# A change to a kernel

A Trainium2 kernel in raw Bass. Each change is traced through the code before it is run; then its result is given, and at the end why.

## The inputs

The reference program's inputs, by name, type and shape:

~~~text
x: float32 [4, 750, 128]
L0_tok_Wl: float32 [124, 128]
L0_tok_bl: float32 [124]
L0_tok_bias: float32 [128]
L0_tok_Wc: float32 [512, 128, 31]
L0_tok_bc: float32 [512]
L0_tok_W2: float32 [128, 512]
L0_tok_b2: float32 [128]
L0_attn_W_qkv: float32 [128, 192]
L0_attn_W_out: float32 [64, 128]
L0_attn_b_out: float32 [128]
L0_ffn_Wa: float32 [3, 160, 160]
L0_ffn_ba: float32 [3, 160]
L0_ffn_Ws: float32 [3, 160, 160]
L0_ffn_bs: float32 [3, 160]
L1_attn_k: float32 [8, 128, 60, 60]
L1_attn_v: float32 [8, 128, 60, 60]
L1_attn_w_qkvs: float32 [128, 128]
L1_attn_fc_w: float32 [128, 128]
L1_attn_fc_b: float32 [128]
L1_attn_gamma: float32 [128]
L1_attn_beta: float32 [128]
L1_ffn_router_w: float32 [64, 128]
L1_ffn_bias: float32 [64]
L1_ffn_shared_w_gate: float32 [2, 64, 128]
L1_ffn_shared_w_up: float32 [2, 64, 128]
L1_ffn_shared_w_down: float32 [2, 128, 64]
L1_ffn_w_gate: float32 [64, 64, 128]
L1_ffn_w_up: float32 [64, 64, 128]
L1_ffn_w_down: float32 [64, 128, 64]
~~~

## The kernel

This version passes the check below. Parts that the changes do not touch are left out, as marked.

~~~python
from contextlib import ExitStack, contextmanager
import numpy as np
import concourse.bass as bass
from concourse import mybir
F32 = mybir.dt.float32
F16 = mybir.dt.float16
ALU = mybir.AluOpType
ACT = mybir.ActivationFunctionType
AX = mybir.AxisListType.X
B, T_IN, C = 4, 750, 128
HEADS, TAPS = 4, 31
HID = 512
MC = HID // 128
T = T_IN - TAPS + 1
P = 120
# ... lines 16 to 18 left out
WT = 96
WIN = WT + TAPS - 1
ROW = HEADS * WIN
NW = 8
GW = 4
TP = NW * WT
KEYS = 7200
KW = 128
KT = KEYS // KW
TAIL = KEYS - KT * KW
CH = 4 * KW
NCH = KEYS // CH
TILES = KT + 1
CHUNKS = NCH + 1
MAXIMA = NCH * R + 1
E, FF, TOPK = 64, 64, 6
CAP = int(B * T * TOPK * 2.0 / E)
PAIRS = E // 2
NSEQ = PAIRS + 1
MT = 480
NMC = B * T // MT
ALLP = (PAIRS + 1) * NMC
SETS = 3
ASETS = 4
GSETS = 4
GATED = [[n for n in range(1, NSEQ) if n % GSETS == u] for u in range(GSETS)]
EPS = 1e-5
SELU_SCALE = 1.0507009873554804934193349852946
SELU_ALPHA = 1.6732632423543772848170429916717
W_SCALE = 256.0
X_SCALE = 16.0
A_SCALE = 4.0
NWP = 6
EV, OD = (TAPS + 1) // 2, TAPS // 2
XP = TP // 2
WPIECE = 2 * (EV // 2) * 128
DOWN, ATTN, MIX, MAX = "down", "attn", "mix", "max"
MIX_SPAN, ATTN_SPAN = (1, 43), (3, 48)
ATTN_STEPS = ([("stats", 0), ("norm", 0), ("transpose", 0), ("query", 0), ("value", 0), ("score", 0), ("turn", 0)]
              + [x for r in range(R - 1) for x in (("score", r + 1), ("weigh", r), ("turn", r + 1))]
              + [("weigh", R - 1), ("stats", 1), ("norm", 1), ("stats", 2), ("norm", 2), ("transpose", 1),
                 ("query", 1)])
MIX_STEPS = ([("logits", 0), ("logits", 1), ("taps", 0), ("taps", 1)]
             + [x for j in range(NW) for x in (("band", j), ("apply", j))] + [("split", 0)])
MIX_ALONE = ([("logits", 0), ("logits", 1), ("taps", 0), ("taps", 1), ("high", 0), ("low", 0), ("band", 0)]
             + [x for j in range(NW - 1) for x in (("band", j + 1), ("apply", j))]
# ... lines 65 to 71 stand in the diff
    first = [at for at in range(QUARTERS) if at % 12 in (1, 2, 3, 5, 6, 9, 10)]
    if b == B - 2:
        return list(zip(first, range(len(first))))
    if b != B - 1:
        return []
    times = sorted(list(range(QUARTERS - 2)) + [at for at in range(QUARTERS - 2) if at % 12 in (2, 6, 10)])
    return list(zip(times, range(len(first), R * NCH + 1)))
def max_slot(n):
    last = dict((k, at) for at, k in max_steps(B - 1))
    return 3 if last.get(n, 0) >= 6 and (n % 2 or n == R * NCH) else 2
def slot_before(n):
    return max([k for k in range(n) if max_slot(k) == max_slot(n)], default=None)
def side_steps(b):
    down = [(DOWN, b - 1, "h", k) for k in range(2)] if b else []
    attn = [(ATTN, b - 1, *x) for x in ATTN_STEPS] if b else []
    mix = [(MIX, b + 1, *x) for x in MIX_STEPS] if b + 1 < B else []
    steps = [(at, (MIX, 0, *x)) for at, x in WEIGHTS_AT.items()] if b == 0 else []
    if b == B - 1:
        steps.append((QUARTERS - 2, (MAX, 0, "shift", 0)))
    for row, (first, last) in ((mix, MIX_SPAN), (down + attn, ATTN_SPAN)):
        times = [LONG.get(x[2:], 1) for x in row]
        steps += [(first + sum(times[:n]) * (last - first) // sum(times), x) for n, x in enumerate(row)]
    return sorted(steps, key=lambda x: x[0])
def layer_order(b):
    steps = side_steps(b)
    for i in range(QUARTERS):
        yield i // 12, i // 4 % 3, i % 4, [n for at, n in max_steps(b) if at == i], [x for at, x in steps if at == i]
def shared_turns():
    turns, left, read = {}, {}, {"act_read": 0, "dve_read": 0}
    steps = [(MIX, 0, *x) for x in MIX_ALONE]
    for b in range(B + 1):
        for x in steps + [(DOWN, B - 1, "h", k) for k in range(2)] * (b == B):
            kind, at, what, k = x
            if what not in ("logits", "band", "apply", "h"):
                continue
            bank = 5 if kind == DOWN and at == B - 1 else 3
            if kind == MIX and at == 0:
                bank = ((1, 2) if what == "band" else (3, 0))[k % 2]
            reader = "act_read" if what == "band" else "dve_read"
# ... lines 111 to 116 left out
PAIR_S = {x: n + 1 for n, x in enumerate([("transpose", 0), ("value", 0)] + [("score", r) for r in range(R)]
                                         + [("transpose", 1)])}
PAIR_T = {x: n + 1 for n, x in enumerate([("query", 0)] + [x for r in range(R) for x in (("turn", r), ("weigh", r))]
# ... lines 120 to 123 left out
POST_STEPS = [("pe", "turn", 0, 1, 0), ("act", "turn", 0, 2, 3), ("pe", "turn", 1, 2, 3), ("act", "turn", 1, 3, 6),
              ("pe", "fc", 0, 3, 6), ("dve", "fc", 0, 4, 9), ("pe", "fc", 1, 4, 9), ("dve", "fc", 1, 5, 12),
              ("dve", "sum", 0, 6, 14), ("dve", "sum", 1, 7, 16), ("dve", "stats", 0, 8, 18), ("dve", "stats", 1, 9, 20),
              ("dve", "stats", 2, 10, 22), ("act", "norm", 0, 12, 25), ("act", "norm", 1, 13, 27),
              ("dve", "gamma", 0, 14, 29), ("dve", "gamma", 1, 15, 31), ("dve", "beta", 0, 16, 34),
              ("dve", "beta", 1, 17, 36), ("dve", "add", 0, 18, 38), ("dve", "add", 1, 19, 40),
              ("dve", "stats", 3, 20, 42), ("dve", "stats", 4, 21, 44), ("dve", "stats", 5, 22, 46),
              ("act", "norm", 2, 24, 49), ("act", "norm", 3, 25, 51), ("pe", "x", 0, 26, 53), ("act", "x", 0, 27, 56),
# ... lines 132 to 139 left out
END_STEPS = [("dve", "sum", 0, 0, 45), ("dve", "sum", 1, 0, 46), ("dve", "stats", 0, 0, 47), ("dve", "stats", 1, 0, 48),
             ("dve", "stats", 2, 0, 49), ("act", "norm", 0, 0, 51), ("act", "norm", 1, 0, 52), ("dve", "add", 0, 0, 53),
             ("dve", "add", 1, 0, 54), ("dve", "stats", 3, 0, 55), ("dve", "stats", 4, 0, 56),
             ("dve", "stats", 5, 1, 0), ("act", "norm", 2, 1, 4), ("act", "norm", 3, 1, 5), ("pe", "x", 0, 1, 7),
# ... lines 144 to 146 left out
SOLO_STEPS = ([("dve", "stats", 0, 1), ("dve", "stats", 1, 2), ("dve", "stats", 2, 2), ("act", "norm", 0, 4),
               ("act", "norm", 1, 5)]
              + [x for n, what in enumerate(("x", "query", "value")) for k in range(2)
# ... lines 150 to 174 left out
USE = {x: n + 1 for n, x in enumerate(beside(None, "pe"))}
# ... lines 176 to 179 left out
DONE = {x: n + 1 for n, x in enumerate(ITEMS)}
TURN = {x: n for n, x in enumerate(x for x in ITEMS if x[1] != "tail")}
# ... lines 182 to 191 left out
        before = self.base + self.n - first * per
# ... lines 193 to 213 left out
def tower(nc, d, out):
    ctx = ExitStack()
    with ctx:
        def sb(name, shape, dt=F32):
            return ctx.enter_context(nc.sbuf_tensor(name, shape, dt))
# ... lines 219 to 224 left out
        ident = sb("ident", [128, 128])
        ones = sb("ones", [128, 128])
        ones16 = sb("ones16", [128, 128], F16)
        causal = sb("causal", [P, P])
        before = sb("before", [P, P], F16)
        bc_sb = sb("bc_sb", [128, MC])
        tokb = sb("tokb", [128, 1])
        w2_sb = sb("w2_sb", [128, MC, C])
        rows = sb("rows", [P, 6, C])
        rw_sb = sb("rw_sb", [128, E])
        rb_sb = sb("rb_sb", [P, E])
# ... lines 236 to 241 left out
        stats = sb("stats", [P, R, 6])
# ... lines 243 to 284 left out
        taps = [gates32[0:WT, n * ROW:n * ROW + GW * HEADS * TAPS].rearrange("p (a k) -> p a k", k=TAPS) for n in range(2)]
        band = [gates32[0:WT, n * ROW:(n + 1) * ROW] for n in range(2)]
        xsum = gates32[:, 2 * ROW:2 * ROW + XP]
        region_c = Region(sb("region_c", [128, REGION_C]), REGION_C)
        wq_sb = region_c.take(128)[0:64]
        wk_sb = region_c.take(128)[0:64]
        wv_sb = region_c.take(128)[0:64]
        wo_sb = region_c.take(128)[0:64]
        w1_sb = region_c.take(128)
        fc_sb = region_c.take(128)
        region_c.at = 0
        xn = region_c.take(R, C)[0:P]
        yT = region_c.take(T)
        qg = region_c.take(T)
        v0 = region_c.take(R, C)[0:P]
        pr = region_c.take(T)[0:P]
        prT = region_c.take(T)[0:P]
        at_c = region_c.at
        region_c.at = 0
        wc_f = [region_c.take(WPIECE) for _ in range(2)]
        region_c.at = 0
        p_hi = [region_c.take(T, dtype=F16) for _ in range(2)]
        p_lo = [region_c.take(T, dtype=F16) for _ in range(2)]
        region_c.at = at_c
        even_sb = region_c.take(HALF + 1)
        z_even = region_c.take(HALF)
        z_odd = region_c.take(HALF)
        zn = region_c.take(HALF)
        bandT = [gates32[0:WIN, 2 * ROW:2 * ROW + HEADS * WT]]
        wq_sb = region_c.take(128)[0:64]
        wk_sb = region_c.take(128)[0:64]
        wv_sb = region_c.take(128)[0:64]
        wo_sb = region_c.take(128)[0:64]
        w1_sb = region_c.take(128)
        fc_sb = region_c.take(128)
        keys_at = region_c.at - 6 * 128
        ytmp = region_c.take(TP)
        xt = ytmp
        mask = region_c.take(2, TAPS)[0:WT]
        wmx = region_c.take(GW * HEADS)[0:WT]
        wsum = region_c.take(GW * HEADS)[0:WT]
        wrs = region_c.take(GW * HEADS)[0:WT]
# ... lines 327 to 332 stand in the diff
        xw += [region_k.take(C)[0:WIN] for _ in range(NBAND - 2)]
        assert region_k.at <= region_k.words
        region_c.at = keys_at
        kf = [region_c.take(CH) for _ in range(2)]
        region_c.at = keys_at + CH
        k16 = region_c.take(CH, dtype=F16)
        region_c.at = keys_at + 2 * CH
        vf = [region_c.take(CH) for _ in range(2)]
        kf_tail = region_c.take(TAIL)
        vf_tail = region_c.take(TAIL)
        region_c.at += -region_c.at % 8
        vt = [region_c.take(2, CH, dtype=F16) for _ in range(2)]
        vt_tail = region_c.take(2, KW, dtype=F16)
        k16 = [k16, vt[1][:, 0]]
        region_c.at = keys_at
        wf = [region_c.take(NSEQ * 128 // NWP) for _ in range(2)]
        region_c.at = 2 * T
        xnT = region_c.take(T)
        probs = region_c.take(R, E + 2)[0:P]
        rep = region_c.take(R, E + 2)[0:P]
        slot = rep
        top8 = region_c.take(R, 8)[0:P]
        top6 = region_c.take(R, 8)[0:P]
        msk = region_c.take(R, E, dtype=F16)[0:P]
        y0 = region_c.take(R, C)[0:P]
        gate2 = y0[:, :, 0:E]
        gate_t = region_c.take(T)[0:E]
        router_end = region_c.at
        shift = [region_c.take(R, P, dtype=F16)[0:P] for _ in range(2)]
        mxk = region_c.take(R, CHUNKS)[0:P]
        assert region_c.at <= keys_at
        region_c.at = 3 * T
        xn_l = region_c.take(R, C)[0:P]
        v0_l = region_c.take(R, C)[0:P]
        pr_l = region_c.take(T)[0:P]
        assert region_c.at <= router_end
        prT_l = xn_l.rearrange("p r c -> p (r c)")[:, 0:T]
        yT_l, qg_l = (gates32[:, n * T:(n + 1) * T] for n in range(2))
        region_c.at = 0
        region_k.at = KSET
        out_cm = region_k.take(MT)
        sg = [region_k.take(MT) for _ in range(SETS)]
        ac = [region_k.take(MT) for _ in range(ASETS)]
        a_hi = [region_k.take(MT, dtype=F16) for _ in range(ASETS)]
        a_lo = [region_k.take(MT, dtype=F16) for _ in range(ASETS)]
        fin = region_k.take(MT // P, C)[0:P]
        region_c.at = 0
# ... lines 380 to 386 stand in the diff
            s_full s_free t_full t_free nmax_ready norm_done var_ready rstd_ready q_hi_done q_done
            post_full post_free k16_in k16_ready first_ps first_free klo_ready v_split mx_ps mx_free shift_ready
            st_ps p_hi_ready exp_sum lo_ready pv_done acc_free rden_ready wf_done
            shifted_logits logits_exp msk_ready gates_ready gate_turned gates_out
            gate_ps up_ps up_free silu_done a_ready a_hi_ready a_lo_ready down_done
            out_cm_ready out_ps fin_ready fin_out""".split()
        s = {n: sem(n) for n in names}
        s_written = [sem(f"band_written{u}") for u in range(2)]
        s_wc = [sem(f"wc_in{u}") for u in range(2)]
        s_band = [sem(f"band_in{u}") for u in range(NBAND)]
        s_kf = [sem(f"kf_in{u}") for u in range(2)]
        s_vf = [sem(f"vf_in{u}") for u in range(2)]
        s_wf = [sem(f"wf_in{u}") for u in range(2)]
        s_tail = sem("tail_in")
        s_gt = [sem(f"gates_in{u}") for u in range(GSETS)]
        s_vt = [sem(f"v_turned{u}") for u in range(2)]
        s_vt_tail = sem("v_tail_turned")
        def bank(n, parts=128):
            return ps[0:parts, n]
        def two(n, parts=128):
            return ps[0:parts, n:n + 2, 0:HALF]
        def halves(ap):
            return ap.rearrange("p (a b) -> p a b", a=2)
        def band_taps(i):
            return bass.AP(tensor=band_dram.tensor, offset=i * ROW,
                           ap=[[NW * ROW + 1, WT], [WIN, GW * HEADS], [1, TAPS]])
        def taps_of(n):
            piece = wc_f[n % 2].rearrange("p (t c) -> p t c", c=128)
            return piece[:, 0:8], piece[:, 8:16]
        def product_bank(b, m, p):
            return (MC * b + m + p) % 2
        def attn_banks(b):
            return 4
        def band_buffer(b, j):
            if b == 0:
                return (j + 2) % NBAND, j // NBAND + 1
            return j % 2, 1 + NW // 2 * (b - 1) + j // 2 + 1
        def post_bank(b):
# ... lines 425 to 434 stand in the diff
        MIX_IN = 16 * (len(mix_loads) + 2)
        CONST_IN = 16 * (len(const_loads) + len(row_loads) + 1)
        block = ctx.enter_context(nc.Block())
        @block.sync
        def _(sp):
            sp.dma_start(xt, d["xT"][0]).then_inc(s["x_in"], 16)
            sp.dma_start(wl_sb[:], d["WlT"]).then_inc(s["mix_in"], 16)
            sp.dma_start(bl_sb, d["bl"].partition_broadcast(WT)).then_inc(s["mix_in"], 16)
            for dst, name in mix_loads:
                sp.dma_start(dst[:], d[name]).then_inc(s["mix_in"], 16)
# ... lines 445 to 471 stand in the diff
                sp.wait_ge(s["v_split"], DONE[b, c])
                sp.dma_start_transpose(v_hi[b % 2][:, 4 * c:4 * c + 4, 0:C], vt[u][:, 0]).then_inc(s_vt[u], 16)
                sp.dma_start_transpose(v_lo[b % 2][:, 4 * c:4 * c + 4, :], vt[u][:, 1]).then_inc(s_vt[u], 16)
            def turn_tail(b):
                sp.wait_ge(s["v_split"], DONE[b, "tail"])
                sp.dma_start_transpose(v_hi[b % 2][:, KT:KT + 1, 0:C], vt_tail[:, 0]).then_inc(s_vt_tail, 16)
                sp.dma_start_transpose(v_lo[b % 2][:, KT:KT + 1, :], vt_tail[:, 1]).then_inc(s_vt_tail, 16)
            turns = list(TURN)
            def turn_of(n):
                b, c = turns[n]
                if n == 0:
                    sp.wait_ge(s["prod_full"], 3 * MC * B - 1)
                if (b, c) == (1, 0):
                    sp.wait_ge(s["shared_full"], len(SHARED))
                turn(b, c)
                if c == 0:
                    turn_tail(b)
            for b, c in ITEMS:
                if c == "tail":
                    if b:
                        sp.wait_ge(s["klo_ready"], 2 + DONE[b - 1, "tail"])
                        sp.wait_ge(s["v_split"], DONE[b - 1, "tail"])
                    sp.dma_start(kf_tail, d["k"][b, :, KT * KW:]).then_inc(s_tail, 16)
                    sp.dma_start(vf_tail, d["v"][b, :, KT * KW:]).then_inc(s_tail, 16)
                    continue
                n = TURN[b, c]
                u, at = n % 2, slice(c * CH, (c + 1) * CH)
                if n >= 2:
                    sp.wait_ge(s["klo_ready"], 2 + DONE[turns[n - 2]])
                elif n == 0:
                    sp.wait_ge(s["k16_ready"], NCH)
                else:
                    sp.wait_ge(s["first_ps"], R * NCH + 1)
                sp.dma_start(kf[u], d["k"][b, :, at]).then_inc(s_kf[u], 16)
                if n >= 2:
                    sp.wait_ge(s["v_split"], DONE[turns[n - 2]])
                sp.dma_start(vf[u], d["v"][b, :, at]).then_inc(s_vf[u], 16)
                if n >= 2:
# ... lines 510 to 519 left out
            def spread(c, n):
                u = n % GSETS
                if c or n > GSETS:
                    sp.wait_ge(s["gated_ready"], PAIRS * c + n - GSETS if n > GSETS
# ... lines 524 to 542 left out
        def _(pool):
# ... lines 544 to 548 left out
            g.memset(xsum, 0.0).then_inc(s["zero_ready"], 1)
# ... lines 550 to 555 left out
            g.memset(ones[:], 1.0).then_inc(s["ones_ready"], 1)
            pool.wait_ge(s["mix_in"], MIX_IN)
            pool.dma_start(wc_f[0], d["WcT"][0]).then_inc(s_wc[0], 16)
            own = Order(pool, s["pool_own"])
# ... lines 560 to 594 left out
            pool.wait_ge(s["wprod_ps"], 1)
# ... lines 596 to 598 left out
            for b in range(1, B):
                work = [(at + 0.25, "power", 3 * (b - 1) + x[3] + 1) for at, x in side_steps(b) if x[2] == "stats"]
# ... lines 601 to 624 left out
            def split(b, c):
# ... lines 626 to 629 left out
                pool.wait_ge(s["ones_ready"], 1)
# ... lines 631 to 642 left out
            for b, c in ITEMS:
# ... lines 644 to 663 left out
                if b >= 2:
                    tiles = [t for e, what, k, t, _ in POST_STEPS if (e, what) == ("dve", "stats") and k % 3 == 2]
                    for n, t in enumerate(tiles):
# ... lines 667 to 681 left out
            for n in range(ALLP):
                low_part(n, n % SETS)
                for k in range(2):
                    if (POST, B - 1, "stats", 3 * k + 2) in beside(B, "dve", pair=n):
                        power_of_variance(3 * B + 2 * (B - 1) + k + 1)
        @block.scalar
        def _(act):
            a = nc.scalar
            act.wait_ge(s["ones_ready"], 1)
            a.activation(warm[:], ones[:, 0:1], ACT.Exp).then_inc(s["warm_done"], 1)
            act.wait_ge(s["zero_ready"], 1)
            for n in range(2):
                act.dma_start(band_dram.rearrange("p i (a n) -> p i a n", a=2)[:, :, n],
                              xsum[0:WT, 0:ROW // 2].unsqueeze(1).broadcast_to((WT, NW, ROW // 2))
                              ).then_inc(s["zero_out"], 16)
            def mix(b, what, k):
                if what == "logits":
                    act.wait_ge(s["shifted"], 2 * b + k + 1)
                    a.activation(taps[k], taps[k], ACT.Exp).then_inc(s["exp_done"], 1)
                elif what == "taps":
                    act.wait_ge(s["zero_out"], 32)
                    act.wait_ge(s["w_ready"], 2 * b + k + 1)
                    act.dma_start(band_taps(GW * k), taps[k]).then_inc(s_written[k], 16)
                elif what == "band":
                    turn, bk = shared(b, what, k)
                    act.wait_ge(s["shared_full"], turn)
                    a.activation(bandT[k % 2 * (b == 0)], bank(bk, WIN)[:, 0:HEADS * WT], ACT.Copy
                                 ).then_inc(s["act_read"], 1)
                elif what == "split":
                    act.wait_ge(s["y_mixed"], b + 1)
                    y = ytmp.rearrange("p (n two) -> p n two", two=2)
                    for n, src in enumerate((y[:, :, 0], y[:, :, 1], xsum)):
# ... lines 714 to 728 left out
            def normalise(dst, src, n, rs=range(R)):
                act.wait_ge(s["rstd_ready"], n)
                for r in rs:
                    last = a.activation(dst[:, r, :], src[:, r, :], ACT.Identity, bias=nbias[:, r:r + 1],
# ... lines 733 to 735 left out
            def attn(b, what, k):
                bk = attn_banks(b)
                if what == "norm":
# ... lines 739 to 770 left out
            def weight_products():
                act.wait_ge(s["wprod_ps"], 1)
                for n, (dst, scale) in enumerate(((g0, 64 ** -0.5), (m0, 1.0), (g1, C ** -0.5), (m1, 1.0))):
                    last = a.activation(dst[:], bank(6)[:, 128 * n:128 * (n + 1)], ACT.Copy, scale=scale)
                last.then_inc(s["wprod_sb"], 1)
            for b in range(B):
                for m, p, quarter, early, steps in layer_order(b):
                    if (b, m, p, quarter) == (0, 1, 0, 0):
                        weight_products()
                    if quarter == 3:
# ... lines 781 to 797 left out
            def solo(b, what, k):
                half = slice(k * HALF, (k + 1) * HALF)
                n1 = min(k + 1, 4) * P if k < 4 else HALF
                if what == "norm":
# ... lines 802 to 832 left out
            def end(b, what, k):
                half = slice(k * HALF, (k + 1) * HALF)
                if what == "norm":
# ... lines 836 to 843 left out
            def post(b, what, k):
                bk = post_bank(b)
                half = slice(k * HALF, (k + 1) * HALF)
                if what == "norm":
# ... lines 848 to 914 left out
        def _(dve):
            v = nc.vector
            own = Order(dve, s["dve_own"])
            dve.wait_ge(s["mix_in"], MIX_IN)
            def mix(b, what, k):
                if what == "logits":
                    turn, bk = shared(b, what, k)
                    dve.wait_ge(s["shared_full"], turn)
                    n = GW * HEADS * TAPS
                    own.link(v.tensor_tensor(taps[k].rearrange("p (j h) k -> p j (h k)", j=GW),
# ... lines 925 to 927 left out
                    edge = taps[k][:, 0:HEADS] if k == 0 else taps[k][:, (GW - 1) * HEADS:]
                    own.link(v.tensor_tensor(edge, edge, mask[:, k:k + 1, :].broadcast_to((WT, HEADS, TAPS)),
                                             ALU.add))
                    own.link(v.tensor_reduce(wmx, taps[k], AX, ALU.max))
                    v.tensor_tensor(taps[k], taps[k], wmx.unsqueeze(2).broadcast_to((WT, GW * HEADS, TAPS)),
                                    ALU.subtract).then_inc(s["shifted"], 1)
                    dve.wait_ge(s["shifted"], 2 * b + k + 1)
                elif what == "taps":
                    dve.wait_ge(s["exp_done"], 2 * b + k + 1)
                    own.link(v.tensor_reduce(wsum, taps[k], AX, ALU.add))
                    own.link(v.reciprocal(wrs, wsum))
                    v.tensor_tensor(taps[k], taps[k], wrs.unsqueeze(2).broadcast_to((WT, GW * HEADS, TAPS)),
                                    ALU.mult).then_inc(s["w_ready"], 1)
                elif what == "apply":
                    turn, bk = shared(b, what, k)
                    dve.wait_ge(s["shared_full"], turn)
                    own.link(v.tensor_scalar(ytmp[:, k * WT:(k + 1) * WT], bank(bk)[:, 0:WT], tokb[:], None, ALU.add))
                    dve.sem_inc(s["dve_read"], 1)
                elif what == "split":
# ... lines 947 to 952 left out
                    for n, src in enumerate((y[:, :, 0], y[:, :, 1], xsum)):
# ... lines 954 to 956 left out
                elif what == "low":
                    dve.wait_ge(s["wc_hi_ready"], k + 1)
                    e, o = taps_of(k)
                    for p, src in enumerate((e, o[:, 0:8 - k % 2])):
# ... lines 961 to 975 left out
            def selu(b, m, odd, z):
                n = 2 * (MC * b + m) + odd
                bias = bc_sb[:, m:m + 1]
# ... lines 979 to 1004 left out
            def down(b, k):
                turn, bk = shared(b, "h", k, DOWN)
                dve.wait_ge(s["shared_full"], turn)
                own.link(v.tensor_tensor(h[:, b * R + 3 * k:b * R + 3 * k + 3, :],
                                         bank(bk, P)[:, 0:3 * C].rearrange("p (r c) -> p r c", c=C),
                                         rows[:, 0:1, :].broadcast_to((P, 3, C)), ALU.add))
                dve.sem_inc(s["dve_read"], 1)
            def statistics(src, n, parts=range(3)):
                for part in parts:
                    if part < 2:
                        for r in range(3 * part, 3 * part + 3):
                            last = v.bn_stats(stats[:, r, :], src[:, r, :])
# ... lines 1017 to 1022 left out
                    for r in range(R):
                        last = v.bn_aggr(mv[:, r, :], stats[:, r, :])
                    last.then_inc(s["var_ready"], 1)
                    dve.wait_ge(s["var_ready"], n)
            def attn(b, what, k):
                bk = attn_banks(b)
                x = h[:, b * R:(b + 1) * R, :]
                if (what, k) == ("stats", 0):
# ... lines 1031 to 1036 left out
                elif what == "score":
                    dve.wait_ge(s["s_full"], NS * b + PAIR_S[what, k])
                    diag = bank(bk + k // 3, P)[:, (k % 3) * P:(k % 3 + 1) * P]
                    own.link(v.tensor_tensor(diag, diag, causal[:], ALU.add))
# ... lines 1041 to 1043 left out
                    own.link(last)
                    own.link(v.tensor_reduce(nm[:, k:k + 1], mx2[:, 0:1 + k // 3], AX, ALU.max, negate=True))
                    dve.sem_inc(s["nmax_ready"], 1)
                elif what == "weigh":
                    own.link(v.tensor_reduce(den[:, k:k + 1], sums[:, k, 0:1 + k // 3], AX, ALU.add))
                    own.link(v.reciprocal(rden[:, k:k + 1], den[:, k:k + 1]))
                    dve.wait_ge(s["t_full"], NT * b + PAIR_T[what, k])
                    own.link(v.scalar_tensor_tensor(out=x[:, k, :], in0=bank(bk + 2, P)[:, 0:C],
                                                    scalar=rden[:, k:k + 1], in1=x[:, k, :],
                                                    op0=ALU.mult, op1=ALU.add))
                    dve.sem_inc(s["t_free"], 1)
                elif (what, k) == ("stats", 1):
                    own.link(v.tensor_tensor(x, x, rows[:, 1:2, :].broadcast_to((P, R, C)), ALU.add))
                    statistics(x, 3 * b + 2)
                elif (what, k) == ("stats", 2):
                    dve.wait_ge(s["norm_done"], 3 * b + 2)
                    own.link(v.tensor_tensor(x, x, xn, ALU.add))
                    statistics(x, 3 * b + 3)
                elif (what, k) == ("query", 1):
                    dve.wait_ge(s["q_hi_done"], b + 1)
                    own.link(v.tensor_tensor(halves(q_lo[:, b, :]), two(bk + 2), halves(q_hi[:, b, :]), ALU.subtract))
                    dve.sem_inc(s["t_free"], 1)
                    dve.sem_inc(s["q_done"], 1)
            def shifts(b):
                if b:
                    dve.wait_ge(s["mx_free"], 1 + MAXIMA * b)
                own.link(v.tensor_reduce(nm[:], mxk if b else mx0[:], AX, ALU.max, negate=True))
                v.tensor_tensor(shift[b % 2] if b else shift0[:], ident[0:P, 0:P].unsqueeze(1).broadcast_to((P, R, P)),
                                nm[:].unsqueeze(2).broadcast_to((P, R, P)), ALU.mult).then_inc(s["shift_ready"], 1)
            def first_maximum(n):
                dve.wait_ge(s["first_ps"], n + 1)
                if n == R * NCH:
                    v.tensor_reduce(mx0[:, :, 0], bank(3, P)[:, 0:R * TAIL].rearrange("p (r k) -> p r k", r=R), AX, ALU.max
                                    ).then_inc(s["first_free"], 1)
                    dve.wait_ge(s["first_free"], n + 1)
                    return
                dst = mx0[:, n % R, n // R + 1:n // R + 2]
                v.tensor_reduce(dst, bank(max_slot(n), P), AX, ALU.max).then_inc(s["first_free"], 1)
# ... lines 1082 to 1090 stand in the diff
                        product_done(b, m, p)
                    for n in early[1:]:
                        first_maximum(n)
                    for kind, at, what, k in steps:
                        if kind == MIX:
                            mix(at, what, k)
                        if kind == ATTN:
                            attn(at, what, k)
                        if kind == DOWN:
                            down(at, k)
                        if what == "shift":
                            shifts(0)
            def low_part(b, t, u, parts=KW):
                dve.wait_ge(s["exp_sum"], TILES * b + t + 1)
                v.tensor_tensor(halves(p_lo[u][0:parts]), two(2 * u, parts), halves(p_hi[u][0:parts]),
                                ALU.subtract).then_inc(s["lo_ready"], 1)
            def maximum_of(b, c, r):
                dve.wait_ge(s["mx_ps"], MAXIMA * (b - 1) + 1 + R * c + r + 1)
                v.tensor_reduce(mxk[:, r, c + 1:c + 2], bank(4, P), AX, ALU.max).then_inc(s["mx_free"], 1)
            def prepare(b, c, part):
                maximum_of(b, c, (0, 2, 3, 5)[part])
            def prepare_second(b, c, part):
                if part % 2 == 0:
                    maximum_of(b, c, (1, None, 4)[part])
            def prepare_tail(b):
                dve.wait_ge(s["mx_ps"], MAXIMA * (b - 1) + 1)
                v.tensor_reduce(mxk[:, :, 0], bank(4, P)[:, 0:R * TAIL].rearrange("p (r k) -> p r k", r=R),
                                AX, ALU.max).then_inc(s["mx_free"], 1)
            def step(kind, b, what, k):
                {SOLO: solo, END: end, POST: post}[kind](b, what, k)
            def solo(b, what, k):
                x = h[:, b * R:(b + 1) * R, :]
                if what == "stats":
                    statistics(x, 3 * b + 1, (k,))
                elif what == "score":
                    dve.wait_ge(s["post_full"], USE[SOLO, b, what, k])
                    n1 = (k + 1 if k < 4 else k - 2) * P
                    diag = bank(5, P)[:, n1 - P:n1]
                    own.link(v.tensor_tensor(diag, diag, causal[:], ALU.add))
# ... lines 1130 to 1143 left out
            def end(b, what, k):
                x, y = h[:, b * R:(b + 1) * R, :], xres[:, b * R:(b + 1) * R, :]
                xh, yh = (z[:, 3 * (k % 2):3 * (k % 2) + 3, :] for z in (x, y))
                if what == "sum":
                    own.link(v.tensor_tensor(xh, xh, rows[:, 1:2, :].broadcast_to((P, 3, C)), ALU.add))
                elif what == "stats":
# ... lines 1150 to 1159 left out
            def post(b, what, k):
# ... lines 1161 to 1169 left out
                elif what == "sum":
                    own.link(v.tensor_tensor(xh, xh, rows[:, 2:3, :].broadcast_to((P, 3, C)), ALU.add))
                elif what == "stats":
                    statistics(x if k < 3 else y, 3 * B + 2 * b + k // 3 + 1, (k % 3,))
                elif what in ("gamma", "beta"):
                    dve.wait_ge(s["norm_done"], 3 * B + 2 * b + 1)
                    n = 3 if what == "gamma" else 4
                    own.link(v.tensor_tensor(xh, xh, rows[:, n:n + 1, :].broadcast_to((P, 3, C)),
# ... lines 1178 to 1184 left out
                elif what == "logits":
                    dve.wait_ge(s["post_full"], USE[POST, b, what, k])
                    logits = bank(bk, P)[:, 0:R * E].rearrange("p (r e) -> p r e", e=E)
                    own.link(v.tensor_tensor(probs[:, :, 0:E], logits, rb_sb[:].unsqueeze(1).broadcast_to((P, R, E)),
# ... lines 1189 to 1268 left out
            def product(n, u, m, w, turn):
# ... lines 1270 to 1272 left out
                v.scalar_tensor_tensor(out=gated, in0=gated, scalar=A_SCALE / X_SCALE ** 2, in1=gt[w],
                                       op0=ALU.mult, op1=ALU.mult).then_inc(s["gated_ready"], 1)
                dve.wait_ge(s["silu_done"], n + 1)
                dve.wait_ge(s["gated_ready"], m)
                dve.wait_ge(s["down_done"], n + 1)
                v.tensor_tensor(ac[n % ASETS], sg[u], gated, ALU.mult).then_inc(s["a_ready"], 1)
                dve.wait_ge(s["a_ready"], n + 1)
                dve.sem_inc(s["up_free"], 1)
            def shared_product(n, u):
                dve.wait_ge(s["silu_done"], n + 1)
                dve.wait_ge(s["up_ps"], n + 1)
                dve.wait_ge(s["down_done"], n + 1)
                own.link(v.scalar_tensor_tensor(out=ac[n % ASETS], in0=sg[u], scalar=A_SCALE * 0.5 / X_SCALE,
                                                in1=bank(2 * u + 1)[:, 0:MT], op0=ALU.mult, op1=ALU.mult))
                dve.sem_inc(s["up_free"], 1)
                dve.sem_inc(s["a_ready"], 1)
            def chunk_done(c):
                dve.wait_ge(s["out_ps"], c + 1)
                dve.wait_ge(s["fin_out"], 16 * (c + 1))
                own.link(v.tensor_tensor(fin, bank(turn_bank(c), P).rearrange("p (r c) -> p r c", c=C),
                                         h[:, c * (MT // P):(c + 1) * (MT // P), :], ALU.add))
                dve.sem_inc(s["fin_ready"], 1)
            for n in range(ALLP):
                c, m = n // NSEQ, n % NSEQ
                if m == 0:
                    shared_product(n, n % SETS)
                else:
                    product(n, n % SETS, PAIRS * c + m, m % GSETS, len(GATED[m % GSETS]) * c + GATED[m % GSETS].index(m) + 1)
                if c and m == (6 if c < 3 else 8):
                    chunk_done(c - 1)
                for x in beside(B, "dve", pair=n):
                    step(*x)
            chunk_done(NMC - 1)
        @block.tensor
        def _(pe):
            mm = nc.tensor.matmul
            def mix(b, what, k):
                if (MIX, b, what, k) not in SHARED:
                    return
                _, bk, left, _ = SHARED[MIX, b, what, k]
                if what == "logits":
# ... lines 1314 to 1320 stand in the diff
                    pe.wait_ge(s[left[0]], left[1])
                if what == "logits":
                    for j in range(GW):
                        o = bank(bk, WT)[:, j * HEADS * TAPS:(j + 1) * HEADS * TAPS]
                        last = mm(o, xt[:, (GW * k + j) * WT:(GW * k + j + 1) * WT], wl_sb, start=True, stop=True)
                elif what == "band":
                    for g in range(HEADS):
                        last = nc.tensor.transpose(bank(bk, WIN)[:, g * WT:(g + 1) * WT],
# ... lines 1329 to 1334 stand in the diff
                last.then_inc(s["shared_full"], 1)
            def down(b, k):
                pe.wait_ge(s["z_ready"], 2 * MC * (b + 1))
                _, bk, left, _ = SHARED[DOWN, b, "h", k]
                if left:
                    pe.wait_ge(s[left[0]], left[1])
                for r in range(3):
                    t = (3 * k + r) * P
                    for m in range(MC):
                        last = mm(bank(bk, P)[:, r * C:(r + 1) * C], zz[:, m, t:t + P], w2_sb[:, m, :],
                                  start=(m == 0), stop=(m == MC - 1))
                last.then_inc(s["shared_full"], 1)
            def attn(b, what, k):
                bk = attn_banks(b)
                if what in ("stats", "norm"):
                    return
                if (what, k) in PAIR_S:
                    full = s["s_full"]
                    if NS * b + PAIR_S[what, k] > 1:
                        pe.wait_ge(s["s_free"], NS * b + PAIR_S[what, k] - 1)
                else:
                    full = s["t_full"]
                    if NT * b + PAIR_T[what, k] > 1:
                        pe.wait_ge(s["t_free"], NT * b + PAIR_T[what, k] - 1)
                if what == "transpose":
                    pe.wait_ge(s["norm_done"], 3 * b + 1 + 2 * k)
                    src = xn if k == 0 else xres[:, b * R:(b + 1) * R, :]
                    for r in range(R):
                        last = nc.tensor.transpose(bank(bk + r // 3)[:, (r % 3) * P:(r % 3 + 1) * P], src[:, r, :],
                                                   ident[0:P, 0:P])
                elif what == "query":
                    pe.wait_ge(s["s_free"], NS * b + PAIR_S["transpose", k])
                    for u in range(2):
                        last = mm(bank(bk + 2 + u)[:, 0:HALF], (g0, g1)[k][:], yT[:, u * HALF:(u + 1) * HALF],
                                  start=True, stop=True)
                elif what == "value":
                    for r in range(R):
                        last = mm(bank(bk + r // 3, P)[:, (r % 3) * C:(r % 3 + 1) * C], yT[:, r * P:(r + 1) * P],
# ... lines 1373 to 1381 left out
                elif what == "turn":
                    pe.wait_ge(s["s_free"], NS * b + PAIR_S["score", k])
                    for t in range(k + 1):
                        last = nc.tensor.transpose(bank(bk + 2 + t // 3, P)[:, (t % 3) * P:(t % 3 + 1) * P],
                                                   pr[:, t * P:(t + 1) * P], ident[0:P, 0:P])
# ... lines 1387 to 1408 left out
            def conv(b, m, p, quarter, early):
                n = (EV, OD, EV)[p]
                if quarter == 0:
# ... lines 1412 to 1420 left out
                if b == 0 and p == 0 and quarter == 2:
# ... lines 1422 to 1426 left out
                for j in range(4 * quarter, min(4 * quarter + 4, n)):
# ... lines 1428 to 1433 left out
                if quarter == 3:
# ... lines 1435 to 1437 left out
            pe.wait_ge(s["mix_in"], MIX_IN)
            pe.wait_ge(s["ones_ready"], 1)
            for what, k in MIX_ALONE:
                mix(0, what, k)
            def weight_products():
                pe.wait_ge(s["const_in"], CONST_IN)
                mm(bank(6)[:, 0:128], wq_sb, wk_sb, start=True, stop=True)
                mm(bank(6)[:, 128:256], wv_sb, wo_sb, start=True, stop=True)
                mm(bank(6)[:, 256:384], w1_sb, w1_sb, start=True, stop=True)
                mm(bank(6)[:, 384:512], w1_sb, fc_sb, start=True, stop=True).then_inc(s["wprod_ps"], 1)
            for b in range(B):
                for m, p, quarter, early, steps in layer_order(b):
                    conv(b, m, p, quarter, early)
                    if (b, m, p, quarter) == (0, 1, 0, 0):
                        weight_products()
                    if b == 0 and (m, p, quarter) == (MC - 1, 2, 3):
                        pe.wait_ge(s["wprod_sb"], 1)
# ... lines 1455 to 1463 left out
            def solo(b, what, k):
# ... lines 1465 to 1468 left out
                if what == "x":
                    pe.wait_ge(s["norm_done"], 3 * b + 1)
                    for r in range(3):
                        last = nc.tensor.transpose(bank(5)[:, r * P:(r + 1) * P], xn_l[:, 3 * k + r, :],
                                                   ident[0:P, 0:P])
# ... lines 1474 to 1483 left out
                elif what in ("front", "turn"):
                    first = 3 if what == "turn" and k >= 4 else 0
                    for t in range(first, 3 if what == "front" else k + 1):
                        last = nc.tensor.transpose(bank(5, P)[:, (t - first) * P:(t - first + 1) * P],
                                                   pr_l[:, t * P:(t + 1) * P], ident[0:P, 0:P])
# ... lines 1489 to 1493 left out
            def end(b, what, k):
# ... lines 1495 to 1498 left out
                if what == "x":
                    pe.wait_ge(s["norm_done"], 3 * b + 3)
                    for r in range(3):
                        last = nc.tensor.transpose(bank(5)[:, r * P:(r + 1) * P], xres[:, b * R + 3 * k + r, :],
                                                   ident[0:P, 0:P])
# ... lines 1504 to 1506 left out
            def post(b, what, k):
# ... lines 1508 to 1511 left out
                if what == "turn":
                    pe.wait_ge(s["acc_free"], 2 * (b + 1))
                    for r in range(3):
                        last = nc.tensor.transpose(bank(bk)[:, r * P:(r + 1) * P], y0[:, 3 * k + r, :],
                                                   ident[0:P, 0:P])
# ... lines 1517 to 1520 left out
                elif what == "x":
                    pe.wait_ge(s["norm_done"], 3 * B + 2 * b + 2)
                    for r in range(3):
                        last = nc.tensor.transpose(bank(bk)[:, r * P:(r + 1) * P], xres[:, b * R + 3 * k + r, :],
                                                   ident[0:P, 0:P])
# ... lines 1526 to 1537 left out
                elif what == "gates":
                    pe.wait_ge(s["gates_ready"], b + 1)
                    for r in range(3):
                        last = nc.tensor.transpose(bank(bk, E)[:, r * P:(r + 1) * P], gate2[:, 3 * k + r, :],
                                                   ident[0:P, 0:P])
# ... lines 1543 to 1647 left out
            def up(n):
# ... lines 1649 to 1652 left out
                for k, (wh, wl) in enumerate(((wg_hi, wg_lo), (wu_hi, wu_lo))):
# ... lines 1654 to 1668 left out
            def chunk_done(c):
                pe.wait_ge(s["out_cm_ready"], c + 1)
                for r in range(MT // P):
                    last = nc.tensor.transpose(bank(turn_bank(c), P)[:, r * C:(r + 1) * C], out_cm[:, r * P:(r + 1) * P],
                                               ident[:])
# ... lines 1674 to 1711 left out
def _laid_out(i):
# ... lines 1713 to 1717 left out
    d = {
        "xT": f([xp[b, LEFT:LEFT + TP].T for b in range(B)]),
        "xw": f([xp[b, WT * j:WT * j + WIN] for b in range(B) for j in range(NW)]),
        "WlT": f(np.asarray(i["L0_tok_Wl"]).T),
        "bl": f(i["L0_tok_bl"]).reshape(-1),
        "tok_bias": f(i["L0_tok_bias"]).reshape(-1, 1),
        "WcT": _pieces(np.asarray(i["L0_tok_Wc"])),
        "bc": f(np.asarray(i["L0_tok_bc"]).reshape(MC, 128).T),
        "W2T": f(np.asarray(i["L0_tok_W2"]).T.reshape(MC, 128, C).transpose(1, 0, 2)),
# ... lines 1727 to 1731 left out
        "W1": f(i["L1_attn_w_qkvs"]),
        "fcT": f(np.asarray(i["L1_attn_fc_w"]).T),
# ... lines 1734 to 1737 left out
        "rb": f(i["L1_ffn_bias"]).reshape(1, -1),
    }
    qkv = np.asarray(i["L0_attn_W_qkv"])
    for n, name in enumerate(("WqT", "WkT", "WvT")):
# ... lines 1742 to 1744 left out
    def projection(shared, experts):
        return pieces(np.concatenate([np.asarray(shared), np.asarray(experts)]).reshape(NSEQ * 128, C).T)
# ... lines 1747 to 1755 left out
    d["mask"] = f(np.stack([m[:, 0, 0], m[:, 1, GW - 1]], axis=1))
    d["ident"] = np.eye(128, dtype=np.float32)
    d["causal"] = np.triu(np.full((P, P), -1e30, np.float32), 1)
# ... lines 1759 to 1773 left out
~~~

## The check

Each version is built for the chip and then run in the instruction-level simulator with its race detector on. The run must end, and the outputs must be finite and agree with the reference within bounds. A version can fail by a data race, a semaphore race, a deadlock, NaN or inf, wrong values, a read of memory that it has not written, or a refusal by the build. The simulator fills memory that was never written with NaN and refuses most reads of bytes that still belong to an earlier tile.

## Change 1, to the kernel above

~~~diff
--- before.py
+++ after.py
@@ -65,7 +65,7 @@
              + [("apply", NW - 1), ("split", 0), ("high", 1), ("low", 1), ("sums", 0), ("sums", 1)])
 WEIGHTS_AT = {12 * (m - 1) + at: (what, 2 * m + half) for m in range(1, MC)
               for half in range(2) for at, what in ((4 * half, "high"), (4 * half + 1, "low"), (4 * half + 3, "sums"))}
-LONG = {("taps", 1): 4, ("stats", 0): 2, ("stats", 1): 3, ("stats", 2): 3}
+LONG = {("taps", 1): 4, ("stats", 0): 2, ("norm", 0): 2, ("stats", 1): 3, ("stats", 2): 2, ("norm", 2): 2}
 NBAND = 6
 QUARTERS = 3 * MC * 4
 def max_steps(b):
@@ -327,6 +327,8 @@
         wl_sb = region_c.take(HEADS * TAPS)
         bl_sb = region_c.take(HEADS * TAPS)[0:WT]
         xw = [region_c.take(C)[0:WIN] for _ in range(2)]
+        xw_more = sb("xw_more", [128, (NW - NBAND) * C])
+        xw_more = [xw_more[0:WIN, n * C:(n + 1) * C] for n in range(NW - NBAND)]
         region_k.at = zz_at
         bandT.append(region_k.take(HEADS * WT)[0:WIN])
         band += [region_k.take(ROW)[0:WT] for _ in range(NBAND - 2)]
@@ -380,7 +382,7 @@
         gt = [region_c.take(MT)] + [gates32[:, n * MT:(n + 1) * MT] for n in range(GSETS - 1)]
         gates_dram = nc.dram_tensor("gates_dram", [E, B * T], F32).ap()
         band_dram = nc.dram_tensor("band_dram", [WT, NW, HEADS * WIN], F32).ap()
-        names = """mix_in const_in ones_ready warm_done gated_ready dve_own pool_own wprod_ps wprod_sb zero_ready zero_out
+        names = """mix_in more_in const_in ones_ready warm_done gated_ready dve_own pool_own wprod_ps wprod_sb zero_ready zero_out
             x_in shifted exp_done w_ready y_mixed ysum_ready y_hi_done y_ready
             shared_full act_read dve_read wc_hi_ready wc_lo_ready wc_sum wc_sum_hi wc_ready
             prod_full prod_free zneg_ready zexp_done z_ready ones_columns
@@ -425,10 +427,10 @@
             return 5 if b + 1 < B else 7
         def shared(b, what, k, kind=MIX):
             return SHARED[kind, b, what, k][:2]
-        mix_loads = [(mask, "mask"), (ident, "ident"), (tokb, "tok_bias")]
+        mix_loads = [(mask, "mask"), (ident, "ident"), (tokb, "tok_bias"), (bc_sb, "bc")]
         const_loads = [
             (wq_sb, "WqT"), (wk_sb, "WkT"), (wv_sb, "WvT"), (wo_sb, "Wo"),
-            (w1_sb, "W1"), (fc_sb, "fcT"), (bc_sb, "bc"), (w2_sb, "W2T"), (causal, "causal"),
+            (w1_sb, "W1"), (fc_sb, "fcT"), (w2_sb, "W2T"), (causal, "causal"),
             (before, "before"), (rw_sb, "rwT"),
         ]
         row_loads = ["b2", "bo", "fcb", "gamma", "beta"]
@@ -445,27 +447,29 @@
             for j in range(NBAND):
                 u, _ = band_buffer(0, j)
                 sp.dma_start(xw[u], d["xw"][j]).then_inc(s_band[u], 16)
+            for j in range(NBAND, NW):
+                sp.dma_start(xw_more[j - NBAND], d["xw"][j]).then_inc(s["more_in"], 16)
             for b in range(B):
                 if b:
                     sp.wait_ge(s["y_ready"], 3 * b)
                     sp.dma_start(xt, d["xT"][b]).then_inc(s["x_in"], 16)
+                if b == 1:
+                    for dst, name in const_loads:
+                        sp.dma_start(dst[:], d[name]).then_inc(s["const_in"], 16)
+                    sp.dma_start(rb_sb[:], d["rb"].rearrange("a e -> (a e)").partition_broadcast(P)).then_inc(s["const_in"], 16)
+                    for n, name in enumerate(row_loads):
+                        sp.dma_start(rows[:, n, :], d[name].partition_broadcast(P)).then_inc(s["const_in"], 16)
                 for j in range(NW):
                     for k in range(2):
                         if j == (GW * k if b == 0 else 0):
                             sp.wait_ge(s_written[k], 16 * (b + 1))
                     depth = 2 if b else NBAND
                     if j >= depth:
-                        sp.wait_ge(s["shared_full"], shared(b, "apply", j - depth)[0])
+                        sp.wait_ge(s["shared_full"], shared(b, "apply" if b else "band", j - depth)[0])
                     u, _ = band_buffer(b, j)
                     sp.dma_start(band[u], band_dram[:, j]).then_inc(s_band[u], 16)
-                    if b or j >= NBAND:
+                    if b:
                         sp.dma_start(xw[u], d["xw"][NW * b + j]).then_inc(s_band[u], 16)
-                if b == 0:
-                    for dst, name in const_loads:
-                        sp.dma_start(dst[:], d[name]).then_inc(s["const_in"], 16)
-                    sp.dma_start(rb_sb[:], d["rb"].rearrange("a e -> (a e)").partition_broadcast(P)).then_inc(s["const_in"], 16)
-                    for n, name in enumerate(row_loads):
-                        sp.dma_start(rows[:, n, :], d[name].partition_broadcast(P)).then_inc(s["const_in"], 16)
             sp.wait_ge(s["y_ready"], 3 * B)
             def turn(b, c):
                 u = TURN[b, c] % 2
@@ -1082,9 +1086,9 @@
             for what, k in MIX_ALONE:
                 mix(0, what, k)
             for b in range(B):
-                if b == 0:
-                    dve.wait_ge(s["const_in"], CONST_IN)
                 for m, p, quarter, early, steps in layer_order(b):
+                    if (b, m, p, quarter) == (0, 1, 0, 0):
+                        dve.wait_ge(s["const_in"], CONST_IN)
                     for n in early[:1]:
                         first_maximum(n)
                     if quarter == 3:
@@ -1314,7 +1318,9 @@
                     pe.wait_ge(s["x_in"], 16 * (b + 1))
                 elif what == "band":
                     u, n = band_buffer(b, k)
-                    pe.wait_ge(s_band[u], 32 * n)
+                    pe.wait_ge(s_band[u], 32 * n - 16 * (b == 0 and k >= NBAND))
+                    if b == 0 and k >= NBAND:
+                        pe.wait_ge(s["more_in"], 16 * (NW - NBAND))
                 elif what == "apply":
                     pe.wait_ge(s["act_read"], SHARED[MIX, b, "band", k][3])
                 if left:
@@ -1329,6 +1335,8 @@
                                                    band[u][:, g * WIN:(g + 1) * WIN], ident[0:WT, 0:WT])
                 else:
                     x, w = xw[band_buffer(b, k)[0]], bandT[k % 2 * (b == 0)]
+                    if b == 0 and k >= NBAND:
+                        x = xw_more[k - NBAND]
                     for g in range(HEADS):
                         rows32 = slice(32 * g, 32 * g + 32)
                         last = mm(ps[rows32, bk, 0:WT], x[:, rows32], w[:, g * WT:(g + 1) * WT], start=True, stop=True)
~~~

### Trace

1. The hunks in order.
   - `LONG`: weights of ("norm",0), ("stats",2), ("norm",2). It feeds `side_steps`, so it moves attention steps on every engine.
   - `xw_more`: a new SBUF tensor [128, 256] fp32, cut into two [126, 128] views.
   - `more_in`: a new semaphore name.
   - `bc_sb` moves from `const_loads` to `mix_loads`.
   - SP: two new loads into `xw_more`. The const loads move into `b == 1`, after the `y_ready` wait and the xT load. For b = 0 the band reload waits for "band" j-6 instead of "apply" j-6, and xw is no longer reloaded.
   - DVE: the `const_in` wait moves to (0,1,0,0).
   - PE: new band thresholds, a `more_in` wait, and x taken from `xw_more` for k = 6, 7.

2. Counts on `mix_in` and `const_in`. `MIX_IN = 16 * (len(mix_loads) + 2)` becomes 96. SP issues WlT, bl and four loads, which is six times 16. `CONST_IN` has 10 const loads, 5 rows and 1 rb, so 256, and the moved block issues 10 + 1 + 5 = 16 DMAs. Both follow the list lengths.

3. Who reads `bc_sb` before `const_in`? DVE `selu` for m = 0 now runs without the `const_in` wait. DVE has `dve.wait_ge(s["mix_in"], MIX_IN)` at its top, which covers all six loads. If ACT reads it in its left-out quarter-3 lines, ACT has earlier waited on `shifted`, which DVE raises only after that wait. The read is ordered.

4. Other constants that DVE reads in b = 0, m = 0. Side steps there are mix(1) and the weight pieces. Mix reads `bl_sb`, `mask` and `tokb`, all on `mix_in`. `rows` and `causal` appear in down and attn, whose lists are empty for b = 0. `first_maximum` starts at b = B-2. The next possible use is at m = 1 or later, after the wait. PE reads wq to fc in `weight_products` behind its own `const_in` wait, and `w2_sb` in down at b = 1.

5. Can the delayed const loads deadlock? PE stops at (0,1,0,0) for `const_in` = 256. Before issuing them SP needs: `s_written` 16 at j = 0 and j = 4, `shared_full` for band 0 and band 1, then `y_ready` 3. All of those come from the `MIX_ALONE` prologue: ACT taps, PE bands, and the split of batch 0 on ACT and DVE. None needs a layer step of m = 1 or a constant of the moved group. On PE, ACT and DVE `MIX_ALONE` comes before the engine's own `for b` loop in the printed code. SP has no other wait between `y_ready` and the const loads, so PE is released. ACT waits on `wprod_ps`, which follows. Pool's printed wait on `wprod_ps` is met the same way.

6. Do the const destinations hold something live at that later time? `wq_sb` to `fc_sb` are taken after `zn` and before `ytmp`; `w2_sb`, `rows` and `causal` are separate tensors. `wc_f` sits at region offset 0 and `xt` is `ytmp`, just past `fc_sb`. Keys loaded at `keys_at` come after. No overlap shows.

7. Band reload in b = 0. j = 6: u = (6+2)%6 = 2, the buffer of j = 0. `band[2]` is read only by the PE transposes of band 0, and `last.then_inc(s["shared_full"], 1)` follows the last of them. Matmuls complete in program order by the Trainium skill on TensorE, so the turn of band 0 means all four have read. The same holds for j = 7, u = 3, band 1. The dropped "apply" wait guarded `xw[2]` and `xw[3]`, and those are not rewritten in b = 0, because the load is now under `if b:`.

8. Counts on `s_band`. Buffer 2: xw0 16, band0 16, band6 16, total 48. PE for k = 0 waits 32·1; for k = 6, n = 6//6+1 = 2, so 64 - 16 = 48. Could band6's increments stand in for xw0's in the wait for 32? Band6 is issued only after the turn of band 0, itself behind that wait, so no. Buffer 0: j = 4 gives 32, then (b = 1, j = 0) has n = 2 and 32 more, 64 = 32·2. Buffer 1 follows j = 5 likewise. Buffers 2 and 3 are not used after b = 0, since `j % 2` selects 0 or 1, so the missing 16 disturbs no later count.

9. `more_in`: two DMAs, waited in full as 16·2 = 32 at k = 6 and k = 7. No partial value is waited on. The matmul operand is `xw_more[k-6][:, rows32]`, 126 partitions from 0, fp32, matching `bandT` with 126 partitions. Apply 6 comes after band 6 on PE, so the data has landed. The comprehension reads `xw_more` before the name is rebound.

10. Other hazards of an earlier band reload. `taps[n]` shares `gates32` with `band[n]` for n = 0, 1 only; j = 4 and 5 load those after both `s_written` waits. j = 6 and 7 write `region_k` buffers 2 and 3. zz overlaps these, but z follows products, which follow y, which needs every apply. Rewriting `band_dram` for batch 1 comes after PE logits(1), behind all s_band waits. For b = 1, j = 0 and 1 carry no shared wait, and `y_ready` 3 covers apply 7.

11. The `LONG` shift. down + attn has 31 entries; the sum goes from 36 to 37. Down stays at quarters 3 and 4. stats 0: 3 + 90//37 = 5. norm 0: cum 4, 3 + 180//37 = 7 (was 8). transpose 0: 10 (was 9). stats 1: cum 27, 3 + 32 = 35. norm 1: 39. stats 2: 40. norm 2: cum 33, 3 + 40 = 43 (was 44). transpose 1: 45. query 1: 46. All stay below 48 and in the same mutual order. Pool's power work is at stats + 0.25, ahead of the norms at 7, 39 and 43.

12. Does the shift upset a shared bank? `shared_turns` names only logits, band, apply and h. Mix weights are unchanged and down's quarters are unchanged, so those turns keep their order. Attention uses banks 4 to 7, with order fixed by `s_free` and `t_free`. `first_maximum` slot 3 begins at quarter 6 or later, after down at 4. PE, ACT and DVE all take the order from `layer_order`, so none of them sees another sequence. Pool's merging lines and ACT's quarter 3 are left out; norm 0 and norm 2 now fall in a quarter 3, as norm 1 at 39 already did.

13. Space: `xw_more` adds 1024 bytes per partition. The total cannot be formed from the printed lines, so a small chance of refusal remains.

14. Weighing. Every dropped wait has a replacement, and the counts agree. The riskiest new access is the DMA into `band[2]` for j = 6 before apply 0 is done. The `shared_full` turn of band 0 closes it, together with `if b:` on the xw load. What remains is SBUF space and the unseen Pool order. The forecast is that it passes.

Verdict before the run: it passes the check (chance of passing: 86 in 100).

### Result

The version passed the check. It also gave the right result on a Trainium2 chip.

## Why change 1 passed

A near version deadlocked:

~~~text
DeadlockException: Deadlock detected!
simulate(): machine quiescent with 18 timeline(s) still parked — deadlock:
  core 0 I-10488: parked on SemWait { wait: SyncWait { sync_type: semaphore, id: 187, ant_name: Some("band_in2"), wait_mode: sem_ge_imm, wait_value: Some(64), wait_reg: None }, receive_overhead_ns: 12 }
  core 0 I-1248: parked on SemWait { wait: SyncWait { sync_type: semaphore, id: 124, ant_name: Some("wc_lo_ready"), wait_mode: sem_ge_imm, wait_value: Some(2), wait_reg: None }, receive_overhead_ns: 8 }
[cut]
~~~

From that version to this one:

~~~diff
--- before.py
+++ after.py
@@ -466,5 +466,5 @@
                     depth = 2 if b else NBAND
                     if j >= depth:
-                        sp.wait_ge(s["shared_full"], shared(b, "apply", j - depth)[0])
+                        sp.wait_ge(s["shared_full"], shared(b, "apply" if b else "band", j - depth)[0])
                     u, _ = band_buffer(b, j)
                     sp.dma_start(band[u], band_dram[:, j]).then_inc(s_band[u], 16)
@@ -1319,5 +1319,5 @@
                 elif what == "band":
                     u, n = band_buffer(b, k)
-                    pe.wait_ge(s_band[u], 32 * n - 16 * (n > 1 and u < NW - NBAND))
+                    pe.wait_ge(s_band[u], 32 * n - 16 * (b == 0 and k >= NBAND))
                     if b == 0 and k >= NBAND:
                         pe.wait_ge(s["more_in"], 16 * (NW - NBAND))
~~~

For batch 0, `band_buffer` gives k = 6 and 7 the buffers (k + 2) % 6 = 2 and 3, with n = 2. Their xw rows now arrive in `xw_more` and count on `more_in`. `s_band[2]` and `s_band[3]` therefore get only first xw, first band and second band: 48. The line `32 * n - 16 * (b == 0 and k >= NBAND)` asks for exactly 48.

The near version subtracted 16 where `n > 1 and u < NW - NBAND`, meaning u < 2. At k = 6, u = 2, so it asked for the full 64. The message prints just that: `band_in2` with `wait_value: Some(64)`. The park on `wc_lo_ready` is likely a consequence.

The near formula would also have asked 16 too little of buffers 0 and 1 from batch 1 on. At b = 1, j = 0 it gives 48, while xw and band together reach 64 (not run, since the deadlock comes first). The present form keeps 64 there.

The other differing line is the SP wait on "band". It is safe because `last.then_inc(s["shared_full"], 1)` follows the last transpose of that band, and xw is reloaded only under `if b:`. By the TensorE page, matmuls complete in program order. The near run does not test this line: its stricter wait on "apply" 0 is met before band 6 on PE, so it does not cause the deadlock.

The trace in hindsight. The forecast was right. Step 8 decided it, with total 48 against 64 - 16 = 48 for buffer 2, and 64 for buffer 0 at b = 1; step 7 closed the earlier band reload. Recounted: 96 on `mix_in`, 256 on `const_in`, weights 36 to 37, and norms at 7, 39 and 43 all agree. The result settles the two doubts left open: the SBUF space in step 13, and the left-out Pool and ACT lines that steps 3, 11 and 12 leaned on.

To carry over. When a load leaves a per-buffer semaphore, run the index map to find which buffers and uses lose that increment, then compare every later threshold on each buffer with the sum actually issued.
